# A change to a kernel

A Trainium2 kernel in raw Bass. Each change is traced through the code before it is run; then its result is given, and at the end why.

## The inputs

From the reference program:

~~~python
kernel_name = 'mk_vit_tower_cls_d1_tok_img1024_r4_d450f7'
~~~

The reference program's inputs, by name, type and shape:

~~~text
x: float32 [128, 3, 224, 224]
cls_tok: float32 [1, 1, 256]
L0_tok_W: float32 [256, 768]
L0_tok_b: float32 [256]
L0_attn_W_DQ: float32 [128, 16]
L0_attn_W_UQ: float32 [16, 128]
L0_attn_W_DKV: float32 [256, 16]
L0_attn_W_UKV: float32 [32, 256]
L0_attn_W_QR: float32 [64, 16]
L0_attn_W_KR: float32 [64, 16]
L0_attn_W_O: float32 [16, 16]
L0_attn_q_norm_w: float32 [16]
L0_attn_k_norm_w: float32 [16]
L0_ffn_cn_w1: float32 [256, 256]
L0_ffn_cn_b1: float32 [256]
L0_ffn_cn_w2: float32 [256, 128]
L0_ffn_cn_b2: float32 [128]
L0_ffn_cn_w3: float32 [128, 64]
L0_ffn_cn_b3: float32 [64]
L0_ffn_cn_w4: float32 [64, 1]
L0_ffn_cn_b4: float32 [1]
L0_ffn_gc_w1: float32 [256, 128]
L0_ffn_gc_b1: float32 [128]
L0_ffn_gc_w2: float32 [128, 64]
L0_ffn_gc_b2: float32 [64]
L0_ffn_gc_w3: float32 [64, 1]
L0_ffn_gc_b3: float32 [1]
L0_ffn_adaptive_range: float32 [1]
~~~

## The kernel

This version passes the check below. Parts that the changes do not touch are left out, as marked.

~~~python
from contextlib import ExitStack
import concourse.bass as bass
from concourse import mybir
F32 = mybir.dt.float32
BF16 = mybir.dt.bfloat16
F32R = mybir.dt.float32r
ALU = mybir.AluOpType
ACT = mybir.ActivationFunctionType
AX = mybir.AxisListType
P = 128
D = 256
FT = D // P
H = 16
HD = D // H
SLOT = 32
HG = H // 4
LN_EPS = 1e-5
RMS_EPS = 1.1920929e-07
NEG = -1e30
# ... lines 20 to 30 stand in the diff
    G1, G2 = a["gc_w1"].shape[1], a["gc_w2"].shape[1]
    N2 = 2 * T
    h1_dram = nc.dram_tensor("h1_scratch", (B, T, D), F32, kind="Internal").ap()
    ctx = ExitStack()
    with ctx:
        def sb(name, shape, dt=F32):
            return ctx.enter_context(nc.sbuf_tensor(name, shape, dt))
        def sem(name):
            return ctx.enter_context(nc.semaphore(name))
        ps = ctx.enter_context(nc.psum_tensor("ps", [P, 8, 512], F32))
        w_tok = sb("w_tok", [P, KT, D])
# ... lines 42 to 52 stand in the diff
        wuqT = sb("wuqT", [DL, HD])
        wdkv = sb("wdkv", [P, 2, HD])
        wukvT = sb("wukvT", [P, 2, 2 * HD])
        wqr = sb("wqr", [NR, HD])
        wkr = sb("wkr", [NR, HD])
        woT = sb("woT", [HD, HD])
        a_v = sb("a_v", [HD, HD])
        small = sb("small", [HD, 4, HD])
# ... lines 61 to 81 left out
        xb = sb("xb", [P, 2, KT, T])
# ... lines 83 to 86 left out
        ve = sb("ve", [P, 2, 1])
        rstd = sb("rstd", [P, 2, 1])
        hn = sb("hn", [P, 2, D])
        hnT = sb("hnT", [P, FT, T])
        qkv = sb("qkv", [P, 2, 2, 4, H, SLOT])
        sq = sb("sq", [P, 2, 2, H, HD])
# ... lines 93 to 105 stand in the diff
        hl = sb("hl", [P, 2, 2, 2, D])
        hk = sb("hk", [P, 2, 2, 2, D])
        st2 = sb("st2", [P, 2, 4, 6])
        mv2 = sb("mv2", [P, 2, 4, 2])
        ve2 = sb("ve2", [P, 2, 4])
        rstd2 = sb("rstd2", [P, 2, 4])
        hn2 = sb("hn2", [P, 2, 4, D])
        X = sb("X", [P, 2, FT, N2])
# ... lines 114 to 117 left out
        alpha = sb("alpha", [P, 2, 2])
        a1 = sb("a1", [P, 2, F1 // P, N2])
        a2 = sb("a2", [F2, 2, N2])
        a3 = sb("a3", [F3, 2, N2])
        th = sb("th", [P, 2, N2])
        cs = sb("cs", [P, 2, N2])
# ... lines 124 to 130 stand in the diff
        s_cp = sem("pool_constants")
        s_cv = sem("dve_constants")
        s_pw = sem("weight_products_ready")
        s_pwc = sem("weight_products_copied")
        x_loaded = [sem("x_loaded0"), sem("x_loaded1")]
        h1_stored = [sem("h1_stored0"), sem("h1_stored1")]
        tok_done = sem("tok_done")
        h_ready = sem("h_ready")
# ... lines 139 to 144 left out
        hnT_ready = sem("hnT_ready")
        qkv_done = sem("qkv_done")
        qkv_ready = sem("qkv_ready")
        sq_ready = sem("sq_ready")
        ss_ready = sem("ss_ready")
        ls_ready = sem("log_ready")
# ... lines 151 to 156 stand in the diff
        kT_ready = sem("kT_ready")
# ... lines 158 to 164 stand in the diff
        pv_done = sem("pv_done")
        ctx0_ready = sem("ctx0_ready")
        ctx1_ready = sem("ctx1_ready")
        ctx_transposed = sem("ctx_transposed")
        rden_done = sem("rden_done")
        att_ready = sem("att_ready")
# ... lines 171 to 181 left out
        cs_ready, u_ready = two("cs_ready"), two("u_ready")
        u1_ready, xd_ready, xp_ready = two("u1_ready"), two("x_dve"), two("x_pool")
        y_done, y_ready = two("y_transposed"), two("y_ready")
        block = ctx.enter_context(nc.Block())
        small_w = [
            (w_tok[:], a["w_tok"]),
# ... lines 188 to 193 stand in the diff
            (cn_w2[:], a["cn_w2"].rearrange("(t p) m -> p t m", p=P)),
            (cn_w3[:], a["cn_w3"]), (cn_w4[:], a["cn_w4"]),
            (cn_b1[:], a["cn_b1"]),
            (cn_b2[:], a["cn_b2"].rearrange("(p o) -> p o", o=1)),
            (cn_b3[:], a["cn_b3"].rearrange("(p o) -> p o", o=1)),
            (cn_b4[:, 0:1], a["cn_b4"].partition_broadcast(P)),
            (gc_w1[:], a["gc_w1"].rearrange("(t p) m -> p t m", p=P)),
            (gc_w2[:], a["gc_w2"]), (gc_w3[:], a["gc_w3"]),
            (gc_b1[:], a["gc_b1"].rearrange("(p o) -> p o", o=1)),
            (gc_b2[:], a["gc_b2"].rearrange("(p o) -> p o", o=1)),
# ... lines 204 to 212 stand in the diff
            with eng.Fori(0, B // 2 - 1) as i:
                step(i * 2 + 2, 0, True, True)
                step(i * 2 + 3, 1, True, True)
            step(B, 0, False, True)
        def later(m, n):
            return not isinstance(m, int) or m >= n
        @block.sync
# ... lines 220 to 228 stand in the diff
                sp.dma_start(xb[:, par, :, 1:T], a["x"][m]).then_inc(x_loaded[par], 16)
            def store_h1(m, par):
                sp.wait_ge(h1_ready, m * 2 + 1)
                sp.dma_start(h1_dram[m, 0:P, :], h1[:, par, 0, :]).then_inc(h1_stored[par], 16)
                sp.wait_ge(h1_ready, m * 2 + 2)
# ... lines 234 to 239 stand in the diff
            with sp.Fori(0, B // 2 - 1) as i:
                for par in range(2):
                    sp.wait_ge(tok_done, i * 4 + 2 * par + 2)
                    load_x(i * 2 + 2 + par, par)
                    store_h1(i * 2 + par, par)
            store_h1(B - 2, 0)
            store_h1(B - 1, 1)
            for par in range(2):
                sp.wait_ge(h1_stored[par], 16 * B)
            def load2(dst, i, c, s):
                for t in range(2):
                    src = h1_dram[:, t * P:t * P + TS[t], :].rearrange("(g n) p d -> g p n d", n=2)
                    sp.dma_start(dst[0:TS[t], c, t, :, :], src[i * 2 + c]).then_inc(s[c], 16)
# ... lines 253 to 255 left out
            def store_out(i, c):
                for t in range(2):
                    sp.wait_ge(y_ready[c], i * 2 + t + 1)
                    dst = out[:, t * P:t * P + TS[t], :].rearrange("(g n) p d -> g p n d", n=2)
                    sp.dma_start(dst[i * 2 + c], hk[0:TS[t], c, t, :, :]).then_inc(out_stored[c], 16)
            if B > 4:
                with sp.Fori(0, B // 4 - 1) as i:
                    for c in range(2):
                        sp.wait_ge(hn2_ready[c], i * 4 + 4)
                        load2(hl, i + 1, c, hl_loaded)
                    for c in range(2):
                        store_out(i, c)
                        sp.wait_ge(out_stored[c], i * 32 + 32)
# ... lines 269 to 271 left out
            for c in range(2):
                sp.wait_ge(out_stored[c], 32 * (B // 4))
        @block.gpsimd
        def _(pool):
            g = nc.gpsimd
            g.memset(ident[:], 0.0).then_inc(s_cp, 1)
            g.memset(mask0[:], 0.0).then_inc(s_cp, 1)
            g.memset(mask1[:], 0.0).then_inc(s_cp, 1)
            g.memset(sign[:], 1.0).then_inc(s_cp, 1)
            g.memset(power[:], -0.5).then_inc(s_cp, 1)
            g.memset(rms_eps[:], RMS_EPS).then_inc(s_cp, 1)
            pool.wait_ge(s_cp, 6)
            g.affine_select(out=ident[:], in_=ident[:], compare_op=ALU.not_equal, fill=1.0, base=0,
                            pattern=[[-1, P]], channel_multiplier=1).then_inc(s_cp, 1)
# ... lines 286 to 292 stand in the diff
                pool.wait_ge(semaphore, value).then_inc(pool_waits, 1)
            def norm(m, t):
                M = TS[t]
                n = m * 2 + t + 1
                wait(mv_ready, n)
                g.tensor_scalar(ve[:M, t, :], mv[:M, t, 1:2], LN_EPS, None, ALU.add).then_inc(ve_done, 1)
                pool.wait_ge(ve_done, n)
                g.tensor_tensor(rstd[:M, t, :], ve[:M, t, :], power[:M, 0:1], ALU.pow).then_inc(rstd_done, 1)
            def k_sum(m, par, t):
                M = TS[t]
                n = m * 2 + t + 1
                pool.wait_ge(qk_normed, n)
                k = qkv[:M, par, t, K, :, 0:HD]
                wk = wk_row[:M, :].rearrange("p (o d) -> p o d", o=1).to_broadcast([M, H, HD])
# ... lines 307 to 312 stand in the diff
                g.affine_select(out=v, in_=v, compare_op=ALU.is_ge, fill=0.0, base=0,
                                pattern=[[0, HG], [1, P]], channel_multiplier=-1).then_inc(m_done, 1)
                wait(e_done, m * 12 + 3 * i + 3)
                v = p1[:T1, i, :, :]
                g.affine_select(out=v, in_=v, compare_op=ALU.is_ge, fill=0.0, base=0,
                                pattern=[[0, HG], [1, T1]], channel_multiplier=-1).then_inc(m_done, 1)
            def residual(m, par):
                for t in range(2):
                    M = TS[t]
                    pool.wait_ge(att_ready, m * 2 + t + 1)
                    if later(m, 2):
                        pool.wait_ge(h1_stored[par], m * 16 - 16 * par)
                    g.tensor_tensor(h1[:M, par, t, :], h[:M, par, t, :], att[:M, t, :], ALU.add)\
                     .then_inc(h1_ready, 1)
            def step(n, par, new, old):
                if new:
                    norm(n, 0)
                    norm(n, 1)
                if old:
                    select(n - 1, 0)
                    select(n - 1, 1)
                if new:
                    k_sum(n, par, 0)
                if old:
# ... lines 337 to 345 stand in the diff
                for t in range(2):
                    M = TS[t]
                    wait(mv2_ready[c], i * 4 + 2 * t + 2)
                    g.tensor_scalar(ve2[:M, c, 2 * t:2 * t + 2], mv2[:M, c, 2 * t:2 * t + 2, 1], LN_EPS, None,
                                    ALU.add).then_inc(ve2_done[c], 1)
                    pool.wait_ge(ve2_done[c], i * 2 + t + 1)
# ... lines 352 to 354 left out
                    for n in range(2):
                        k = 2 * t + n
                        g.tensor_scalar(hn2[:M, c, k, :], hl[:M, c, t, n, :], mv2[:M, c, k, 0:1],
                                        rstd2[:M, c, k:k + 1], ALU.subtract, ALU.mult)\
                         .then_inc(hn2_ready[c], 1)
            def update_x1(i, c, cyc):
# ... lines 361 to 364 left out
                g.tensor_tensor(X[:, c, 1, :], X[:, c, 1, :], u1[:, c, :], ALU.subtract)\
# ... lines 366 to 375 left out
        def _(act):
            s = nc.scalar
            def copy(o, i_):
                return s.activation(o, i_, ACT.Copy)
            def exps(m, i):
# ... lines 381 to 390 stand in the diff
                a, b = t * P, t * P + TS[t]
                copy(hnT[:, :, a:b], ps[:, W[1 - t], 0:N2].rearrange("p (f n) -> p f n", f=FT)[:, :, a:b])\
                    .then_inc(hnT_ready, 1)
            def qkv_copy(m, par, t, f):
                M = TS[t]
                bank = ps[:M, WQ[t][f], :].rearrange("p (s h d) -> p s h d", s=4, d=HD)
                act.wait_ge(qkv_done, m * 4 + 2 * t + f + 1)
                s.activation(sq[:M, t, :, 8 * f:8 * f + 8, :], bank[:, Q:K + 1], ACT.Square).then_inc(sq_ready, 1)
                copy(qkv[:M, par, t, :, 8 * f:8 * f + 8, 0:HD], bank).then_inc(qkv_ready, 1)
            def rms(m, t):
                M = TS[t]
                n = m * 2 + t + 1
                act.wait_ge(ss_ready, n)
                s.activation(ls[:M, t, :], ss[:M, t, :], ACT.Ln, bias=rms_eps[:M, 0:1], scale=1.0 / HD)\
# ... lines 405 to 418 stand in the diff
                    .then_inc(ctx1_ready, 1)
            def step(n, par, new, old):
                if old:
                    qT_copy(n - 1)
                if new:
                    hnT_copy(n, 0)
                    qkv_copy(n, par, 0, 0)
                if old:
                    exps(n - 1, 0)
                if new:
                    qkv_copy(n, par, 0, 1)
                if old:
                    exps(n - 1, 1)
                if new:
                    rms(n, 0)
                    hnT_copy(n, 1)
                    qkv_copy(n, par, 1, 0)
                if old:
# ... lines 437 to 451 stand in the diff
                for f in range(FT):
                    act.wait_ge(x_done[c], i * 2 + f + 1)
                    copy(X[:, c, f, :], ps[:, 4 * c + f, 0:N2]).then_inc(x_ready[c], 1)
            def gnet(i, c):
                act.wait_ge(g_done[c], i * 3 + 1)
                s.activation(ga1[:, c, :], ps[:G1, 4 * c + 3, 0:2], ACT.Gelu, bias=gc_b1[:, 0:1],
                             scale=1.0 / T).then_inc(g_ready[c], 1)
# ... lines 459 to 462 left out
                s.activation(gth[:, c, :], ps[:, 4 * c + 3, 0:2], ACT.Tanh, bias=gc_b3[:, 1:2], scale=0.5)\
                 .then_inc(g_ready[c], 1)
            def layer(i, c, cyc, l):
                n = (i * CYCLES + cyc) * 5
                if l == 0:
                    for mt in range(2):
                        act.wait_ge(l_done[c], n + mt + 1)
                        s.activation(a1[:, c, mt, :], ps[:, 4 * c + mt, 0:N2], ACT.Gelu,
                                     bias=cn_b1[:, mt:mt + 1]).then_inc(l_ready[c], 1)
                elif l == 1:
                    act.wait_ge(l_done[c], n + 3)
                    s.activation(a2[:, c, :], ps[:, 4 * c + 2, 0:N2], ACT.Gelu, bias=cn_b2[:, 0:1])\
                     .then_inc(l_ready[c], 1)
                elif l == 2:
                    act.wait_ge(l_done[c], n + 4)
                    s.activation(a3[:, c, :], ps[:F3, 4 * c + 3, 0:N2], ACT.Gelu, bias=cn_b3[:, 0:1])\
                     .then_inc(l_ready[c], 1)
                else:
                    act.wait_ge(l_done[c], n + 5)
                    s.activation(th[:, c, :], ps[:, 4 * c + 2, 0:N2], ACT.Tanh, bias=cn_b4[:, 1:2], scale=0.5)\
# ... lines 483 to 488 left out
                for cyc in range(CYCLES):
                    for l in range(4):
                        for c in range(2):
                            layer(i, c, cyc, l)
        @block.vector
# ... lines 494 to 511 stand in the diff
            v.tensor_scalar(gc_b3[:, 1:2], gc_b3[:, 0:1], 0.5, None, ALU.mult)
            v.tensor_scalar(c_tf[:], sign[:], ar[:, 0:1], 0.3, ALU.mult, ALU.mult).then_inc(s_cv, 1)
            v.tensor_scalar(c_gf[:], sign[:], ar[:, 0:1], 0.7, ALU.mult, ALU.mult).then_inc(s_cv, 1)
            v.tensor_scalar(c_base[:], sign[:], 0.1, None, ALU.mult).then_inc(s_cv, 1)
            dve.wait_ge(s_pw, 4)
# ... lines 517 to 523 stand in the diff
                M = TS[t]
                dve.wait_ge(tok_done, m * 2 + t + 1)
                if later(m, 2):
                    dve.wait_ge(h1_ready, m * 2 + t - 3)
                v.tensor_tensor(h[:M, par, t, :], ps[:M, W[0], 0:D], tok_add[:M, t, :], ALU.add)\
                 .then_inc(h_ready, 1)
            def stats(m, par, t):
                M = TS[t]
                n = m * 2 + t + 1
                dve.wait_ge(h_ready, n)
                v.bn_stats(st[:M, t, :], h[:M, par, t, :]).then_inc(bn_done, 1)
                dve.wait_ge(bn_done, n).then_inc(dve_waits, 1)
                v.bn_aggr(mv[:M, t, :], st[:M, t, :]).then_inc(mv_ready, 1)
            def hn_apply(m, par, t):
                M = TS[t]
# ... lines 539 to 550 stand in the diff
                v.tensor_reduce(ss[:M, t, :], sq[:M, t].rearrange("p s h d -> p (s h) d"), AX.X, ALU.add)\
                 .then_inc(ss_ready, 1)
            def rms_mul(m, par, t):
                M = TS[t]
                dve.wait_ge(rs_ready, m * 2 + t + 1)
                qk = qkv[:M, par, t, Q:K + 1, :, 0:HD]
                r = rs[:M, t, :].rearrange("p (s h o) -> p s h o", s=2, o=1).to_broadcast([M, 2, H, HD])
                v.tensor_tensor(qk, qk, r, ALU.mult).then_inc(qk_normed, 1)
            def ctx0(m):
                dve.wait_ge(pv_done, m * 2 + 1)
# ... lines 561 to 571 stand in the diff
                    c = ps[:M, TT[t], :].rearrange("p (h d) -> p h d", d=SLOT)
                    dve.wait_ge(ctx_transposed, m * 2 + t + 1)
                    v.reciprocal(rden[:M, t, :], c[:, :, HD]).then_inc(rden_done, 1)
                    dve.wait_ge(rden_done, m * 2 + t + 1)
                    if later(m, 1):
                        dve.wait_ge(h1_ready, m * 2 + t - 1)
                    r = rden[:M, t, :].rearrange("p (h o) -> p h o", o=1).to_broadcast([M, H, HD])
                    v.tensor_tensor(att[:M, t, :].rearrange("p (h d) -> p h d", d=HD), c[:, :, 0:HD], r,
                                    ALU.mult).then_inc(att_ready, 1)
# ... lines 581 to 592 stand in the diff
                    embed(n, par, 0)
                    stats(n, par, 0)
                if old:
                    kT_copy(n - 1)
                if new:
                    hn_apply(n, par, 0)
                if old:
                    for i in range(3):
                        maxima(n - 1, i)
                if new:
                    embed(n, par, 1)
# ... lines 604 to 610 stand in the diff
                        rms_sum(n, t)
                        rms_mul(n, par, t)
                if old:
                    ctx0(n - 1)
                    attend(n - 1)
            images(dve, step)
            def stats2(i, c):
                for t in range(2):
                    M = TS[t]
# ... lines 620 to 625 left out
            def gsums(i, c):
                dve.wait_ge(x_ready[c], i * 2 + 2)
                v.tensor_reduce(gsum[:, c, :, :], X[:, c, :, :].rearrange("p f (n t) -> p (f n) t", t=T), AX.X,
                                ALU.add).then_inc(gsum_ready[c], 1)
            def alphas(i, c):
                dve.wait_ge(g_ready[c], i * 3 + 3)
                v.tensor_scalar(alpha[:, c, :], gth[:, c, :], c_gf[:, 0:1], c_base[:, 0:1], ALU.mult, ALU.add)\
                 .then_inc(alpha_ready[c], 1)
            def update(i, c, cyc):
# ... lines 635 to 637 left out
                v.tensor_scalar(cs[:, c, 0:T], th[:, c, 0:T], c_tf[:, 0:1], alpha[:, c, 0:1],
                                ALU.mult, ALU.add)
                v.tensor_scalar(cs[:, c, T:N2], th[:, c, T:N2], c_tf[:, 0:1], alpha[:, c, 1:2],
                                ALU.mult, ALU.add).then_inc(cs_ready[c], 1)
                dve.wait_ge(cs_ready[c], n)
                v.tensor_tensor(u0[:, c, :], X[:, c, 1, :], cs[:, c, :], ALU.mult).then_inc(u_ready[c], 1)
                v.tensor_tensor(u1[:, c, :], X[:, c, 0, :], cs[:, c, :], ALU.mult).then_inc(u1_ready[c], 1)
                dve.wait_ge(u_ready[c], n)
                dve.wait_ge(u1_ready[c], n)
                v.tensor_tensor(X[:, c, 0, :], X[:, c, 0, :], u0[:, c, :], ALU.add).then_inc(xd_ready[c], 1)
            def finish(i, c):
                dve.wait_ge(hk_loaded[c], i * 32 + 32)
                for t in range(2):
                    M = TS[t]
                    dve.wait_ge(y_done[c], i * 2 + t + 1)
                    y = hk[:M, c, t, :, :]
                    v.tensor_tensor(y, y, ps[:M, 4 * c + t, :].rearrange("p (n d) -> p n d", n=2), ALU.add)\
# ... lines 655 to 668 left out
        def _(pe):
            t_ = nc.tensor
            pe.wait_ge(s_w, N_W)
            t_.matmul(ps[:HD, 0, 0:HD], wdq[:], wuqT[:], start=True, stop=True).then_inc(s_pw, 1)
            for c in range(2):
                mm = t_.matmul(ps[:HD, 1, 0:HD], wdkv[:, c, :], wukvT[:, c, 0:HD], start=c == 0, stop=c == 1)
            mm.then_inc(s_pw, 1)
            for c in range(2):
                mm = t_.matmul(ps[:HD, 2, 0:HD], wukvT[:, c, HD:2 * HD], wdkv[:, c, :], start=c == 0, stop=c == 1)
            mm.then_inc(s_pw, 1)
# ... lines 679 to 689 stand in the diff
                    mm = t_.matmul(ps[:M, W[0], 0:D], xb[:, par, k, t * P:t * P + M], w_tok[:, k, :],
# ... lines 691 to 703 stand in the diff
                pe.wait_ge(hn_ready, m * 2 + t + 1)
                for f in range(FT):
                    mm = t_.transpose(ps[:, W[1 - t], f * T + t * P:f * T + t * P + M],
                                      hn[:M, t, f * P:f * P + P], ident[:M, :M])
                mm.then_inc(hnT_done, 1)
            def project(m, t, f):
                M = TS[t]
# ... lines 711 to 733 stand in the diff
                for j2 in range(2):
# ... lines 735 to 755 stand in the diff
                for j in range(4):
# ... lines 757 to 780 stand in the diff
                if new:
# ... lines 782 to 797 stand in the diff
                    pe.wait_ge(h_ready, n * 2 + 1)
                for i in range(4):
                    if old:
                        scores(o, i)
                    if new and i < 3:
                        tok(n, par, 1, range(i * KT // 3, (i + 1) * KT // 3))
                if new:
# ... lines 805 to 812 stand in the diff
                    pe.wait_ge(h_ready, n * 2 + 2)
# ... lines 814 to 820 stand in the diff
                if old:
                    scoresT(o, 1)
                if new:
                    pe.wait_ge(qkv_ready, n * 4 + 1)
                    hn_transpose(n, 1)
# ... lines 826 to 828 left out
                if old:
                    scoresT(o, 2)
                if new:
                    project(n, 1, 1)
                if old:
                    scoresT(o, 3)
                    if new:
                        pe.wait_ge(qkv_ready, n * 4 + 4)
                    pv(o, opar, 0)
                    pv(o, opar, 1)
# ... lines 839 to 843 left out
            def x_transpose(i, c):
                for f in range(FT):
                    for t in range(2):
                        M = TS[t]
                        if f == 0:
                            pe.wait_ge(hn2_ready[c], i * 4 + 2 * t + 2)
                        for n in range(2):
                            mm = t_.transpose(ps[:, 4 * c + f, n * T + t * P:n * T + t * P + M],
                                              hn2[:M, c, 2 * t + n, f * P:f * P + P], ident[:M, :M])
                    mm.then_inc(x_done[c], 1)
            def gnet(i, c):
                b = 4 * c + 3
                pe.wait_ge(gsum_ready[c], i + 1)
                for f in range(FT):
                    mm = t_.matmul(ps[:G1, b, 0:2], gc_w1[:, f, :], gsum[:, c, f, :], start=f == 0, stop=f == FT - 1)
                mm.then_inc(g_done[c], 1)
                pe.wait_ge(g_ready[c], i * 3 + 1)
                t_.matmul(ps[:G2, b, 0:2], gc_w2[:], ga1[:, c, :], start=True, stop=True).then_inc(g_done[c], 1)
                pe.wait_ge(g_ready[c], i * 3 + 2)
                t_.matmul(ps[:, b, 0:2], gc_w3r[:], ga2[:, c, :], start=True, stop=True).then_inc(g_done[c], 1)
            def layer(i, c, cyc, l):
                n = (i * CYCLES + cyc) * 5
                if l == 0:
                    for mt in range(2):
# ... lines 868 to 872 left out
                        for f in range(FT):
                            mm = t_.matmul(ps[:, 4 * c + mt, 0:N2], cn_w1[:, f, mt * P:mt * P + P], X[:, c, f, :],
                                           start=f == 0, stop=f == FT - 1)
                        mm.then_inc(l_done[c], 1)
                elif l == 1:
                    for f in range(2):
                        pe.wait_ge(l_ready[c], n + f + 1)
                        mm = t_.matmul(ps[:, 4 * c + 2, 0:N2], cn_w2[:, f, :], a1[:, c, f, :], start=f == 0, stop=f == 1)
                    mm.then_inc(l_done[c], 1)
                elif l == 2:
# ... lines 883 to 885 left out
                    t_.matmul(ps[:F3, 4 * c + 3, 0:N2], cn_w3[:], a2[:, c, :], start=True, stop=True)\
                      .then_inc(l_done[c], 1)
                else:
                    pe.wait_ge(l_ready[c], n + 4)
                    t_.matmul(ps[:, 4 * c + 2, 0:N2], cn_w4r[:], a3[:, c, :], start=True, stop=True)\
                      .then_inc(l_done[c], 1)
            def y_transpose(i, c):
                pe.wait_ge(xd_ready[c], i * CYCLES + CYCLES)
                pe.wait_ge(xp_ready[c], i * CYCLES + CYCLES)
                for t in range(2):
                    M = TS[t]
                    for n in range(2):
                        for f in range(FT):
                            mm = t_.transpose(ps[:M, 4 * c + t, n * D + f * P:n * D + f * P + P],
                                              X[:, c, f, n * T + t * P:n * T + t * P + M], ident[:, :])
                    mm.then_inc(y_done[c], 1)
# ... lines 902 to 919 left out
def kernel(**inputs):
# ... lines 921 to 927 left out
    S = 16
    gh, gw = Hh // S, Ww // S
    KT = C * S * S // P
    patches = x.reshape(B, C, gh, S, gw, S).transpose(0, 1, 3, 5, 2, 4).reshape(B, KT, P, gh * gw)
    w = lay("tok_W")
    arrays = {
        "x": patches.transpose(0, 2, 1, 3),
        "cls": np.asarray(inputs["cls_tok"]).reshape(1, D),
        "w_tok": w.T.reshape(KT, P, D).transpose(1, 0, 2),
# ... lines 937 to 941 left out
        "wq": lay("attn_q_norm_w"), "wk": lay("attn_k_norm_w"), "ar": lay("ffn_adaptive_range"),
# ... lines 943 to 958 left out
~~~

## The check

Each version is built for the chip and then run in the instruction-level simulator with its race detector on. The run must end, and the outputs must be finite and agree with the reference within bounds. A version can fail by a data race, a semaphore race, a deadlock, NaN or inf, wrong values, a read of memory that it has not written, or a refusal by the build. The simulator fills memory that was never written with NaN and refuses most reads of bytes that still belong to an earlier tile.

## Change 1, to the kernel above

~~~diff
--- before.py
+++ after.py
@@ -20,11 +20,17 @@
 CYCLES = 3
 LN_EXP_SET = 6
 Q, K, V, R = range(4)
+def head(i, k):
+    half = P // 2
+    j, g = 4 * (i // 2) + k, i % 2
+    return slice(half * g, half * g + half), j, 2 * j + g
 def build(nc, a, out):
     B, _, KT, NP = a["x"].shape
     T = NP + 1
     TS = [P, T - P]
     T1 = TS[1]
+    TE = T + T % 2
+    E1 = TE - P
     DL = a["wdq"].shape[0]
     NR = a["wqr"].shape[0]
     F1, F2, F3 = a["cn_w1"].shape[1], a["cn_w2"].shape[1], a["cn_w3"].shape[1]
@@ -42,11 +48,12 @@
         tok_add = sb("tok_add", [P, 2, D])
         w_qkv = sb("w_qkv", [P, 4, 8, HD])
         wk_row = sb("wk_row", [P, HD])
-        wq_col = sb("wq_col", [P, 1])
+        wq_row = sb("wq_row", [P, HD])
         ident = sb("ident", [P, P])
         ident_b = sb("ident_b", [P, P], BF16)
+        ident_r = sb("ident_r", [P, P], F32R)
         mask0 = sb("mask0", [P, 4, P], BF16)
-        mask1 = sb("mask1", [P, 2, T1 + 1], BF16)
+        mask1 = sb("mask1", [P, 2, E1], BF16)
         rms_eps = sb("rms_eps", [P, 1])
         power = sb("power", [P, 2 * H])
         wdq = sb("wdq", [DL, HD])
@@ -93,13 +100,14 @@
         ss = sb("ss", [P, 2, 2 * H])
         ls = sb("ls", [P, 2, 2 * H])
         rs = sb("rs", [P, 2, 2 * H])
-        qT = sb("qT", [P, HG, T])
-        kT = sb("kT", [P, HG, T])
-        qR = sb("qR", [P, HG, T + 1], F32R)
-        kR = sb("kR", [P, HG, T + 1], F32R)
-        mx = sb("mx", [P, 2, H, SLOT])
-        p0 = sb("p0", [P, 4, HG, T])
-        p1 = sb("p1", [P, 4, HG, T1])
+        q2 = sb("q2", [P, 2, H, 4, HD], F32R)
+        k2 = sb("k2", [P, 2, H, 4, HD], F32R)
+        qT = sb("qT", [P, H // 2, TE], F32R)
+        kT = sb("kT", [P, H // 2, TE], F32R)
+        mx = sb("mx", [P, 2, H])
+        mxT = sb("mxT", [P, TE], F32R)
+        p0 = sb("p0", [P, 4, 4, T])
+        p1 = sb("p1", [P, 4, 4, T1])
         ctxT = sb("ctxT", [P, HG, T])
         rden = sb("rden", [P, 2, H])
         att = sb("att", [P, 2, D])
@@ -124,7 +132,8 @@
         u0 = sb("u0", [P, 2, N2])
         u1 = sb("u1", [P, 2, N2])
         SA, SB, TT, TK, W = 0, (1, 2), (3, 4), 5, (6, 7)
-        KB = (TK, W[1])
+        QB = (TT[0], TT[1], TK, W[1])
+        KB = (SA, SB[0], SB[1], TT[0])
         WQ = ((W[0], W[1]), (W[1], W[0]))
         s_w = sem("weights_loaded")
         s_blk = sem("qkv_blocks_loaded")
@@ -151,6 +160,11 @@
         rs_ready = sem("rs_ready")
         qk_normed = sem("qk_normed")
         kw_done = sem("kw_done")
+        q_high = sem("q_high_parts")
+        k_high = sem("k_high_parts")
+        q2_ready = sem("q2_ready")
+        k2_ready = sem("k2_ready")
+        mxT_ready = sem("mxT_ready")
         k_ready = sem("k_ready")
         qk_transposed = sem("qk_transposed")
         qT_ready = sem("qT_ready")
@@ -158,7 +172,6 @@
         s_done = sem("scores_done")
         s_max = sem("scores_max")
         mx_transposed = sem("mx_transposed")
-        mx_added = sem("mx_added")
         t_done = sem("scoresT_done")
         e_done = sem("exp_done")
         m_done = sem("masked")
@@ -188,6 +201,7 @@
             (tok_add[:, 0, :], a["tok_b"].partition_broadcast(P)),
             (tok_add[:, 1, :], a["tok_b"].partition_broadcast(P)),
             (wk_row[:], a["wk"].partition_broadcast(P)),
+            (wq_row[:], a["wq"].partition_broadcast(P)),
             (wdq[:], a["wdq"]), (wuqT[:], a["wuqT"]), (wdkv[:], a["wdkv"]), (wukvT[:], a["wukvT"]),
             (wqr[:], a["wqr"]), (wkr[:], a["wkr"]), (woT[:], a["woT"]),
             (cn_w1[:], a["cn_w1"].rearrange("(t p) m -> p t m", p=P)),
@@ -204,9 +218,8 @@
             (gc_b3[:, 0:1], a["gc_b3"].partition_broadcast(P)),
             (ar[:], a["ar"].partition_broadcast(P)),
         ]
-        small_q = [(wq_col[SLOT * i:SLOT * i + HD, :], a["wq"].rearrange("(p o) -> p o", o=1))
-                   for i in range(4)]
-        N_W = 16 * (len(small_w) + len(small_q) + 1)
+        N_CV = 14
+        N_W = 16 * (len(small_w) + 1)
         def images(eng, step):
             step(0, 0, True, False)
             step(1, 1, True, True)
@@ -220,9 +233,6 @@
         def _(sp):
             for dst, src in small_w:
                 sp.dma_start(dst, src).then_inc(s_w, 16)
-            sp.wait_ge(s_cv, 2)
-            for dst, src in small_q:
-                sp.dma_start(dst, src).then_inc(s_w, 16)
             sp.wait_ge(s_w, N_W - 16)
             sp.dma_start(tok_add[0:1, 0, :], a["cls"]).then_inc(s_w, 16)
             def load_x(m, par):
@@ -234,6 +244,7 @@
                 sp.dma_start(h1_dram[m, P:T, :], h1[0:T1, par, 1, :]).then_inc(h1_stored[par], 16)
             load_x(0, 0)
             load_x(1, 1)
+            sp.wait_ge(s_cv, 1)
             sp.wait_ge(s_pwc, 5)
             for n in range(8):
                 sp.dma_start(w_qkv[HD * n:HD * n + HD, :, n, :], small[:, :, :]).then_inc(s_blk, 16)
@@ -286,7 +297,7 @@
             g.affine_select(out=mask0[:], in_=mask0[:], compare_op=ALU.is_ge, fill=NEG, base=0,
                             pattern=[[0, 4], [-1, P]], channel_multiplier=1).then_inc(s_cp, 1)
             g.affine_select(out=mask1[:], in_=mask1[:], compare_op=ALU.is_ge, fill=NEG, base=0,
-                            pattern=[[0, 2], [-1, T1 + 1]], channel_multiplier=1).then_inc(s_cp, 1)
+                            pattern=[[0, 2], [-1, E1]], channel_multiplier=1).then_inc(s_cp, 1)
             g.affine_select(out=sign[:], in_=sign[:], compare_op=ALU.is_ge, fill=-1.0, base=P // 2 - 1,
                             pattern=[[0, 1]], channel_multiplier=-1).then_inc(s_cp, 1)
             def wait(semaphore, value):
@@ -307,6 +318,15 @@
                 g.tensor_tensor(k, k, wk, ALU.mult).then_inc(kw_done, 1)
                 pool.wait_ge(kw_done, n)
                 g.tensor_tensor(k, k, qkv[:M, par, t, R, :, 0:HD], ALU.add).then_inc(k_ready, 1)
+            def low_parts(m, par, t):
+                M = TS[t]
+                n = m * 2 + t + 1
+                pool.wait_ge(q_high, n)
+                g.tensor_tensor(q2[:M, t, :, 1, :], qkv[:M, par, t, Q, :, 0:HD], q2[:M, t, :, 0, :].bitcast(F32),
+                                ALU.subtract).then_inc(q2_ready, 1)
+                pool.wait_ge(k_high, n)
+                g.tensor_tensor(k2[:M, t, :, 2, :], qkv[:M, par, t, K, :, 0:HD], k2[:M, t, :, 0, :].bitcast(F32),
+                                ALU.subtract).then_inc(k2_ready, 1)
             def select(m, i):
                 wait(e_done, m * 12 + 3 * i + 2)
                 v = p0[:, i, :, 0:P]
@@ -337,9 +357,12 @@
                     select(n - 1, 2)
                     select(n - 1, 3)
                 if new:
+                    low_parts(n, par, 0)
                     k_sum(n, par, 1)
                 if old:
                     residual(n - 1, 1 - par)
+                if new:
+                    low_parts(n, par, 1)
             pool.wait_ge(s_w, N_W)
             images(pool, step)
             def norm2(i, c):
@@ -381,10 +404,10 @@
                 for jj in range(2):
                     act.wait_ge(t_done, m * 12 + 3 * i + jj + 1)
                     s.activation(p0[:, i, 2 * jj:2 * jj + 2, :],
-                                 ps[:, TT[jj], 0:N2].rearrange("p (a b) -> p a b", b=T),
+                                 ps[:, TT[jj], 0:2 * TE].rearrange("p (a b) -> p a b", b=TE)[:, :, 0:T],
                                  ACT.Exp).then_inc(e_done, 1)
                 act.wait_ge(t_done, m * 12 + 3 * i + 3)
-                s.activation(p1[:T1, i, :, :], ps[:T1, TK, 0:4 * T1].rearrange("p (a b) -> p a b", b=T1),
+                s.activation(p1[:T1, i, :, :], ps[:T1, TK, 0:4 * E1].rearrange("p (a b) -> p a b", b=E1)[:, :, 0:T1],
                              ACT.Exp).then_inc(e_done, 1)
             def hnT_copy(m, t):
                 act.wait_ge(hnT_done, m * 2 + t + 1)
@@ -405,14 +428,19 @@
                  .then_inc(ls_ready, 1)
                 act.wait_ge(ls_ready, n)
                 s.activation(rs[:M, t, :], ls[:M, t, :], ACT.Exp, scale=-0.5).then_inc(rs_ready, 1)
+            def high_parts(m, par, t):
+                M = TS[t]
+                n = m * 2 + t + 1
+                for src, dst, normed, high in ((Q, q2[:M, t, :, 0:3:2, :], qk_normed, q_high),
+                                               (K, k2[:M, t, :, 0:2, :], k_ready, k_high)):
+                    act.wait_ge(normed, n)
+                    x_ = qkv[:M, par, t, src, :, 0:HD].rearrange("p h (o d) -> p h o d", o=1)
+                    copy(dst, x_.to_broadcast([M, H, 2, HD])).then_inc(high, 1)
             def qT_copy(m):
-                for jj in range(2):
-                    act.wait_ge(qk_transposed, m * 4 + jj + 1)
-                    v = ps[:, TT[jj], 0:N2].rearrange("p (a b) -> p a b", b=T)
-                    s.activation(qR[:, 2 * jj:2 * jj + 2, 0:T], v, ACT.Copy, scale=wq_col[:, 0:1])\
-                     .then_inc(qT_ready, 1)
-                    s.activation(qT[:, 2 * jj:2 * jj + 2, :], v, ACT.Copy, scale=wq_col[:, 0:1])\
-                     .then_inc(qT_ready, 1)
+                for b in range(4):
+                    act.wait_ge(qk_transposed, m * 8 + b + 1)
+                    copy(qT[:, 2 * b:2 * b + 2, :], ps[:, QB[b], 0:2 * TE].rearrange("p (a b) -> p a b", b=TE))\
+                        .then_inc(qT_ready, 1)
             def ctx1(m):
                 act.wait_ge(pv_done, m * 2 + 2)
                 copy(ctxT[:, 2:4, :], ps[:, W[0], 0:N2].rearrange("p (a b) -> p a b", b=T))\
@@ -437,15 +465,19 @@
                     exps(n - 1, 2)
                 if new:
                     qkv_copy(n, par, 1, 1)
+                if new:
+                    high_parts(n, par, 0)
                 if old:
                     exps(n - 1, 3)
                 if new:
                     rms(n, 1)
                 if old:
                     ctx1(n - 1)
+                if new:
+                    high_parts(n, par, 1)
             s.add_instruction(mybir.InstLoadActFuncSet(name=nc.get_next_instruction_name(), ins=[], outs=[],
                                                        engine=s.engine, act_func_set_id=LN_EXP_SET))
-            act.wait_ge(s_cv, 12)
+            act.wait_ge(s_cv, N_CV)
             act.wait_ge(s_cp, 10)
             images(act, step)
             def x_copy(i, c):
@@ -494,18 +526,20 @@
         def _(dve):
             v = nc.vector
             v.memset(w_qkv[:], 0.0).then_inc(s_cv, 1)
-            v.memset(wq_col[:], 0.0).then_inc(s_cv, 1)
-            v.memset(mx[:], 0.0).then_inc(s_cv, 1)
             v.memset(qkv[:], 0.0).then_inc(s_cv, 1)
             v.memset(xb[:, :, :, 0:1], 0.0).then_inc(s_cv, 1)
-            v.memset(kR[:, :, T:T + 1].bitcast(F32), 0.0).then_inc(s_cv, 1)
-            dve.wait_ge(s_cv, 4)
-            v.memset(qkv[:, :, :, K:V + 1, :, HD:HD + 1].rearrange("p a t s h o -> p (a t) (s h) o"), 1.0)\
-             .then_inc(s_cv, 1)
+            v.memset(mxT[:].bitcast(F32), 0.0).then_inc(s_cv, 1)
+            v.memset(q2[:].bitcast(F32), 0.0).then_inc(s_cv, 1)
+            v.memset(k2[:].bitcast(F32), 0.0).then_inc(s_cv, 1)
+            dve.wait_ge(s_cv, 2)
+            v.memset(qkv[:, :, :, V, :, HD:HD + 1].rearrange("p a t h o -> p (a t) h o"), 1.0).then_inc(s_cv, 1)
             dve.wait_ge(s_w, N_W)
-            v.tensor_scalar(wq_col[:], wq_col[:], float(HD) ** -0.5, None, ALU.mult).then_inc(s_cv, 1)
+            v.tensor_scalar(wq_row[:], wq_row[:], float(HD) ** -0.5, None, ALU.mult).then_inc(s_cv, 1)
+            dve.wait_ge(s_cv, 8)
+            v.tensor_tensor(wk_row[:], wk_row[:], wq_row[:], ALU.mult).then_inc(s_cv, 1)
             dve.wait_ge(s_cp, 10)
             v.tensor_copy(ident_b[:], ident[:]).then_inc(s_cv, 1)
+            v.tensor_copy(ident_r[:], ident[:]).then_inc(s_cv, 1)
             v.tensor_copy(cn_w4r[:], cn_w4[:, 0:1].to_broadcast([F3, P]))
             v.tensor_copy(gc_w3r[:], gc_w3[:, 0:1].to_broadcast([G2, P]))
             v.tensor_scalar(cn_b4[:, 1:2], cn_b4[:, 0:1], 0.5, None, ALU.mult)
@@ -517,7 +551,7 @@
             v.tensor_copy(small[:, Q, :], ps[:HD, 0, 0:HD]).then_inc(s_pwc, 1)
             v.tensor_copy(small[:, K, :], ps[:HD, 1, 0:HD]).then_inc(s_pwc, 1)
             v.tensor_copy(a_v[:], ps[:HD, 2, 0:HD]).then_inc(s_pwc, 1)
-            v.tensor_copy(small[:, R, :], ps[:HD, 3, 0:HD]).then_inc(s_pwc, 1)
+            v.tensor_tensor(small[:, R, :], ps[:HD, 3, 0:HD], wq_row[:HD, :], ALU.mult).then_inc(s_pwc, 1)
             dve.wait_ge(s_pw, 5)
             v.tensor_copy(small[:, V, :], ps[:HD, 4, 0:HD]).then_inc(s_pwc, 1)
             def embed(m, par, t):
@@ -539,12 +573,9 @@
                 dve.wait_ge(rstd_done, m * 2 + t + 1)
                 v.tensor_scalar(hn[:M, t, :], h[:M, par, t, :], mv[:M, t, 0:1], rstd[:M, t, :],
                                 ALU.subtract, ALU.mult).then_inc(hn_ready, 1)
-            def add_max(m):
-                for jj in range(2):
-                    dve.wait_ge(mx_transposed, m * 2 + jj + 1)
-                    q = qT[:, 2 * jj:2 * jj + 2, :]
-                    v.tensor_tensor(q, q, ps[:, TT[jj], 0:N2].rearrange("p (a b) -> p a b", b=T), ALU.add)\
-                     .then_inc(mx_added, 1)
+            def mxT_copy(m):
+                dve.wait_ge(mx_transposed, m + 1)
+                v.tensor_copy(mxT[:H, 0:T], ps[:H, TT[0], 0:T]).then_inc(mxT_ready, 1)
             def rms_sum(m, t):
                 M = TS[t]
                 dve.wait_ge(sq_ready, m * 4 + 2 * t + 2)
@@ -561,11 +592,10 @@
                 v.tensor_copy(ctxT[:, 0:2, :], ps[:, W[1], 0:N2].rearrange("p (a b) -> p a b", b=T))\
                  .then_inc(ctx0_ready, 1)
             def kT_copy(m):
-                for jj in range(2):
-                    dve.wait_ge(qk_transposed, m * 4 + 3 + jj)
-                    src = ps[:, KB[jj], 0:N2].rearrange("p (a b) -> p a b", b=T)
-                    v.tensor_copy(kR[:, 2 * jj:2 * jj + 2, 0:T], src).then_inc(kT_ready, 1)
-                    v.tensor_copy(kT[:, 2 * jj:2 * jj + 2, :], src).then_inc(kT_ready, 1)
+                for b in range(4):
+                    dve.wait_ge(qk_transposed, m * 8 + 5 + b)
+                    v.tensor_copy(kT[:, 2 * b:2 * b + 2, :], ps[:, KB[b], 0:2 * TE].rearrange("p (a b) -> p a b", b=TE))\
+                     .then_inc(kT_ready, 1)
             def attend(m):
                 for t in range(2):
                     M = TS[t]
@@ -581,12 +611,12 @@
             def maxima(m, i):
                 n = m * 12 + 3 * i
                 dve.wait_ge(s_done, n + 1)
-                v.tensor_reduce(mx[:, 0, i:H:4, HD], ps[:, SA, :].rearrange("p (a b) -> p a b", b=P),
+                v.tensor_reduce(mx[:, 0, head(i, 0)[2]:head(i, 3)[2] + 1:2], ps[:, SA, :].rearrange("p (a b) -> p a b", b=P),
                                 AX.X, ALU.max, negate=True).then_inc(s_max, 1)
                 for jj in range(2):
                     dve.wait_ge(s_done, n + 2 + jj)
-                    v.tensor_reduce(mx[:T1, 1, i + 8 * jj:i + 8 * jj + 5:4, HD],
-                                    ps[:T1, SB[jj], 0:2 * (T + 1)].rearrange("p (a b) -> p a b", b=T + 1),
+                    v.tensor_reduce(mx[:T1, 1, head(i, 2 * jj)[2]:head(i, 2 * jj + 1)[2] + 1:2],
+                                    ps[:T1, SB[jj], 0:2 * TE].rearrange("p (a b) -> p a b", b=TE),
                                     AX.X, ALU.max, negate=True).then_inc(s_max, 1)
             def step(n, par, new, old):
                 if new:
@@ -604,7 +634,7 @@
                     stats(n, par, 1)
                 if old:
                     maxima(n - 1, 3)
-                    add_max(n - 1)
+                    mxT_copy(n - 1)
                 if new:
                     hn_apply(n, par, 1)
                     for t in range(2):
@@ -679,11 +709,9 @@
             t_.matmul(ps[:HD, 3, 0:HD], wkr[:], wqr[:], start=True, stop=True).then_inc(s_pw, 1)
             pe.wait_ge(s_pwc, 3)
             t_.matmul(ps[:HD, 4, 0:HD], a_v[:], woT[:], start=True, stop=True).then_inc(s_pw, 1)
-            pe.wait_ge(s_cv, 12)
+            pe.wait_ge(s_cv, N_CV)
             pe.wait_ge(s_pwc, 5)
             pe.wait_ge(s_cp, 10)
-            def bank(b, n, width):
-                return ps[:, b, 0:n * width].rearrange("p (a b) -> p a b", b=width)
             def tok(m, par, t, ks=None):
                 M = TS[t]
                 for k in range(KT) if ks is None else ks:
@@ -691,13 +719,10 @@
                                    start=k == 0, stop=k == KT - 1)
                 if ks is None or KT - 1 in ks:
                     mm.then_inc(tok_done, 1)
-            def mxT(m, jj):
-                for j2 in range(2):
-                    j = 2 * jj + j2
-                    for t in range(2):
-                        M = TS[t]
-                        mm = t_.transpose(ps[:, TT[jj], j2 * T + t * P:j2 * T + t * P + M],
-                                          mx[:M, t, 4 * j:4 * j + 4, :].rearrange("p h d -> p (h d)"), ident[:M, :M])
+            def mx_transpose(m):
+                for t in range(2):
+                    M = TS[t]
+                    mm = t_.transpose(ps[:H, TT[0], t * P:t * P + M], mx[:M, t, :], ident[:M, :M])
                 mm.then_inc(mx_transposed, 1)
             def hn_transpose(m, t):
                 M = TS[t]
@@ -711,23 +736,27 @@
                 t_.matmul(ps[:M, WQ[t][f], :], hnT[:, f, t * P:t * P + M],
                           w_qkv[:].rearrange("p s h d -> p (s h d)"), start=True, stop=True).then_inc(qkv_done, 1)
             def scoresT(m, i):
-                rows = slice(SLOT * i, SLOT * i + SLOT)
                 n = m * 12 + 3 * i
                 again = i > 0 or later(m, 1)
+                def bank(b, ks, width, keys, queries):
+                    M = keys.stop - keys.start
+                    for x_, k in enumerate(ks):
+                        rows, j, h = head(i, k)
+                        t_.matmul(ps[:M, b, x_ * width:x_ * width + width], kT[rows, j, keys], qT[rows, j, queries],
+                                  start=x_ == 0, stop=False)
+                    for x_, k in enumerate(ks):
+                        rows, j, h = head(i, k)
+                        mm = t_.matmul(ps[:M, b, x_ * width:x_ * width + width],
+                                       ident_r[:, h:h + 1].to_broadcast([P, M]), mxT[:, queries],
+                                       start=False, stop=k == ks[-1])
+                    mm.then_inc(t_done, 1)
                 for jj in range(2):
                     if again:
                         pe.wait_ge(e_done, n - 2 + jj)
-                    for j2 in range(2):
-                        j = 2 * jj + j2
-                        mm = t_.matmul(ps[:, TT[jj], j2 * T:j2 * T + T], kT[rows, j, 0:P], qT[rows, j, :],
-                                       start=True, stop=True)
-                    mm.then_inc(t_done, 1)
+                    bank(TT[jj], (2 * jj, 2 * jj + 1), TE, slice(0, P), slice(0, TE))
                 if again:
                     pe.wait_ge(e_done, n)
-                for j in range(4):
-                    mm = t_.matmul(ps[:T1, TK, j * T1:j * T1 + T1], kT[rows, j, P:T], qT[rows, j, P:T],
-                                   start=True, stop=True)
-                mm.then_inc(t_done, 1)
+                bank(TK, range(4), E1, slice(P, T), slice(P, TE))
             def pv(m, par, jj):
                 if jj == 0:
                     pe.wait_ge(m_done, m * 8 + 8)
@@ -735,21 +764,22 @@
                     j = 2 * jj + j2
                     for i in range(4):
                         t_.matmul(ps[SLOT * i:SLOT * i + SLOT, W[1 - jj], j2 * T:j2 * T + T],
-                                  qkv[:, par, 0, V, 4 * j + i, :], p0[:, i, j, :], start=True, stop=False,
+                                  qkv[:, par, 0, V, 4 * j + i, :], p0[:, j // 2 * 2 + i % 2, (4 * j + i) % 8 // 2, :], start=True, stop=False,
                                   tile_position=(0, SLOT * i))
                     for i in range(4):
                         mm = t_.matmul(ps[SLOT * i:SLOT * i + SLOT, W[1 - jj], j2 * T + P:j2 * T + T],
-                                       qkv[:T1, par, 1, V, 4 * j + i, :], p1[:T1, i, j, :], start=False, stop=True,
+                                       qkv[:T1, par, 1, V, 4 * j + i, :], p1[:T1, j // 2 * 2 + i % 2, (4 * j + i) % 8 // 2, :], start=False, stop=True,
                                        tile_position=(0, SLOT * i))
                 mm.then_inc(pv_done, 1)
-            def qk_transpose(m, par, slot, jj):
-                bank = TT[jj] if slot == Q else KB[jj]
+            def qk_transpose(x2, banks, b):
                 for j2 in range(2):
-                    j = 2 * jj + j2
+                    h = 2 * (2 * b + j2)
                     for t in range(2):
                         M = TS[t]
-                        mm = t_.transpose(ps[:, bank, j2 * T + t * P:j2 * T + t * P + M],
-                                          qkv[:M, par, t, slot, 4 * j:4 * j + 4, :], ident[:M, :M])
+                        ME = (P, E1)[t]
+                        mm = t_.matmul(ps[:, banks[b], j2 * TE + t * P:j2 * TE + t * P + ME],
+                                       x2[:M, t, h:h + 2, :, :].rearrange("p h s d -> p (h s d)"),
+                                       ident_r[:M, :ME], start=True, stop=True)
                 mm.then_inc(qk_transposed, 1)
             def ctx_transpose(m, t):
                 M = TS[t]
@@ -757,24 +787,23 @@
                     mm = t_.transpose(ps[:M, TT[t], j * P:j * P + P], ctxT[:, j, t * P:t * P + M], ident[:, :])
                 mm.then_inc(ctx_transposed, 1)
             def scores(m, i):
-                rows = slice(SLOT * i, SLOT * i + SLOT)
                 n = m * 12 + 3 * i
-                again = i > 0 or later(m, 1)
-                if again:
+                if i > 0:
                     pe.wait_ge(s_max, n - 2)
-                for j in range(4):
-                    t_.matmul(ps[:, SA, j * P:j * P + P], qR[rows, j, 0:P], kR[rows, j, 0:P],
-                              start=j == 0, stop=False)
+                for k in range(4):
+                    rows, j, h = head(i, k)
+                    t_.matmul(ps[:, SA, k * P:k * P + P], qT[rows, j, 0:P], kT[rows, j, 0:P],
+                              start=k == 0, stop=False)
                 t_.matmul(ps[:, SA, :], ident_b[:], mask0[:].rearrange("p a b -> p (a b)"), start=False, stop=True)\
                   .then_inc(s_done, 1)
                 for jj in range(2):
-                    if again:
+                    if i > 0:
                         pe.wait_ge(s_max, n - 1 + jj)
-                    bank = ps[:T1, SB[jj], 0:2 * (T + 1)].rearrange("p (a b) -> p a b", b=T + 1)
-                    for j2 in range(2):
-                        t_.matmul(bank[:, j2, :], qR[rows, 2 * jj + j2, P:T], kR[rows, 2 * jj + j2, :],
-                                  start=j2 == 0, stop=False)
-                    t_.matmul(bank[:, :, P:T + 1], ident_b[:T1, :T1], mask1[:T1], start=False, stop=True)\
+                    bank = ps[:T1, SB[jj], 0:2 * TE].rearrange("p (a b) -> p a b", b=TE)
+                    for x_ in range(2):
+                        rows, j, h = head(i, 2 * jj + x_)
+                        t_.matmul(bank[:, x_, :], qT[rows, j, P:T], kT[rows, j, :], start=x_ == 0, stop=False)
+                    t_.matmul(bank[:, :, P:TE], ident_b[:T1, :T1], mask1[:T1], start=False, stop=True)\
                       .then_inc(s_done, 1)
             def step(n, par, new, old):
                 o, opar = n - 1, 1 - par
@@ -782,16 +811,22 @@
                     pe.wait_ge(x_loaded[par], n * 8 + 16 - 8 * par)
                     if later(n, 1):
                         pe.wait_ge(qkv_ready, n * 4)
-                    tok(n, par, 0)
+                    tok(n, par, 0, range(0, KT // 2))
                 if old:
                     if later(o, 1):
                         pe.wait_ge(att_ready, o * 2)
-                    pe.wait_ge(qk_normed, o * 2 + 2)
-                    qk_transpose(o, opar, Q, 0)
-                    qk_transpose(o, opar, Q, 1)
-                    pe.wait_ge(k_ready, o * 2 + 2)
-                    qk_transpose(o, opar, K, 0)
-                    qk_transpose(o, opar, K, 1)
+                        pe.wait_ge(s_max, o * 12)
+                    pe.wait_ge(q2_ready, o * 2 + 2)
+                    for b in range(4):
+                        qk_transpose(q2, QB, b)
+                    pe.wait_ge(k2_ready, o * 2 + 2)
+                    for b in range(4):
+                        if KB[b] in QB:
+                            pe.wait_ge(qT_ready, o * 4 + QB.index(KB[b]) + 1)
+                        qk_transpose(k2, KB, b)
+                if new:
+                    tok(n, par, 0, range(KT // 2, KT))
+                if old:
                     pe.wait_ge(qT_ready, o * 4 + 4)
                     pe.wait_ge(kT_ready, o * 4 + 4)
                 if new:
@@ -805,8 +840,7 @@
                     hn_transpose(n, 0)
                 if old:
                     pe.wait_ge(s_max, o * 12 + 12)
-                    mxT(o, 0)
-                    mxT(o, 1)
+                    mx_transpose(o)
                 if new:
                     if not old:
                         pe.wait_ge(s_blk, 128)
@@ -814,7 +848,7 @@
                     pe.wait_ge(hnT_ready, n * 2 + 1)
                     project(n, 0, 0)
                 if old:
-                    pe.wait_ge(mx_added, o * 2 + 2)
+                    pe.wait_ge(mxT_ready, o + 1)
                     scoresT(o, 0)
                 if new:
                     project(n, 0, 1)
~~~

### Trace

1. The hunks in order.
- `head(i, k)`: partition half `64*g`, column `j`, head `2j+g`. Adds `TE`, `E1`.
- SBUF: adds `wq_row`, `ident_r`, F32R `q2`/`k2` [P,2,H,4,HD], F32R `qT`/`kT` [P,8,TE], `mx`, `mxT`. Removes `wq_col`, `qR`, `kR`.
- Banks: `QB` = (3,4,5,7), `KB` = (0,1,2,3).
- Semaphores: adds `q_high`, `k_high`, `q2_ready`, `k2_ready`, `mxT_ready`. Removes `mx_added`.
- SP: `wq_row` load, `N_W`, `N_CV = 14`; the `s_cv >= 2` wait is replaced by `s_cv >= 1` before the `w_qkv` DMAs.
- Pool: mask1 width, `low_parts`.
- ACT: `exps` strides, `high_parts`, four-bank `qT_copy`.
- DVE: new preamble, `mxT_copy`, four-bank `kT_copy`, `maxima` indices.
- PE: `mx_transpose`, `scoresT` with the max added by matmul, `pv` indices, `qk_transpose` as matmul, `scores`, `step` with `tok` split in two.

2. Counts. `s_cv`: seven memsets (1 to 7), the `wq_row` scale (8), `wk_row` (9), `ident_b`, `ident_r` (11), then `c_tf`, `c_gf`, `c_base` (14), matching `N_CV`. `N_W`: `small_w` plus cls, and SP waits `N_W - 16`, which agrees. `qk_transposed`: 8 per image; ACT waits m*8+1..4 and DVE m*8+5..8. `qT_ready` and `kT_ready` are 4 per image, as PE waits. `mx_transposed` and `mxT_ready` are 1 per image. `q_high`, `k_high`, `q2_ready`, `k2_ready` are 2 per image.

3. Preamble. Is `wq_row` read before its scale lands? `dve.wait_ge(s_cv, 8)` precedes the `wk_row` product, and also the later `small[:, R, :]` read. `w_qkv` memset is increment 1, and SP waits for it. Does Pool read `wk_row` after DVE rewrites it? `k_sum(0)` waits `qk_normed`, which DVE raises later in its queue than the `wk_row` product, so it is ordered.

4. Deadlock. In step n, ACT `high_parts(n,0)` needs `qk_normed` 2n+1 and `k_ready` 2n+1. DVE `rms_mul(n,0)` needs `rms(n,0)`, earlier on ACT. `rms_sum(n,0)` needs `qkv_copy(n,0,1)`, also earlier. Pool `k_sum(n,0)` follows `select(n-1,1)`, whose exps come earlier on ACT. Pool `select(n-1,3)` needs `exps(n-1,3)`, after `high_parts(n,0)`, which needs nothing later on Pool. `high_parts(n,1)` needs `k_sum(n,1)`, after `low_parts(n,0)`, whose waits are met already. `residual` needs `attend`, which needs `ctx1`, issued before `high_parts(n,1)`. The printed waits form no cycle.

5. `q2`, `k2` have no parity. Can `high_parts(n,0)` overwrite `q2` while `qk_transpose` of n-1 reads it? It follows `exps(n-1,2)`, which waited `t_done` from later matmuls. The Trainium skill, "TensorE: Matmul & The Clock Gate", states that matmuls complete in program order, so that wait closes it. `low_parts` hangs on `q_high`/`k_high` behind it. PE reads after `q2_ready`/`k2_ready` o*2+2. Slot 3 keeps the memset zero.

6. PSUM banks in the new PE step.
- QB 3, 4: last read by `attend(o-1)`, covered by `att_ready >= o*2`.
- QB 5: last read by `exps(o-1,3)`, behind `m_done` before `pv(o-1)`.
- QB 7: last read by `ctx0(o-1)`, which precedes `attend(o-1)` on DVE; also by `qkv_copy(o,1,0)`, covered by `qkv_ready >= n*4`.
- KB 0, 1, 2: read by `maxima(o-1)`, covered by `s_max >= o*12`.
- KB 3: waits `qT_ready >= o*4+1`. ACT then reads banks 4, 5, 7 while PE writes 0 to 3, which are distinct.
- `scores(o,0)` loses its `s_max` wait; it now follows `kT_ready >= o*4+4` and the wait `s_max >= o*12`.
- `mx_transpose` into bank 3 follows `kT_ready`. `scoresT(o,0)` overwrites bank 3 after `mxT_ready`.
- Bank 7 after `qT_copy`: `hn_transpose(n,0)` follows `qT_ready >= o*4+4`.

7. The split `tok` group in bank 6. The interleaved `start=True` matmuls target banks 0 to 5 and 7. The Trainium skill, "PSUM — Partial Sum Buffer", says a first matmul clears written-bits only in its own bank, so bank 6 keeps accumulating. For n=0 both halves run adjacent, and `tok_done` rises in the half holding KT-1. The wait that frees bank 6 from `ctx1` is not altered by the split in the printed lines; the `ctx_transpose` waits are left out.

8. `scoresT` accumulation. In bank `TT[jj]`: x_=0 has `start=True` and clears the bank, x_=1 overwrites on clear bits, and the two max matmuls add on set bits. For TK, M=T1, all matmuls cover the same quadrants. Within each `bank` call `i` is fixed, so its score matmuls use one row half (64 rows); the max matmuls use all 128 rows into the same bank. The same page warns of a collision for different row tiles of one tiling mode writing one bank × quadrant. Here the 64-row matmul and the 128-row one share rows and are not two tiles of one mode. The Trainium skill does not say more on this mix, so a residual risk remains.

9. Unwritten reads. `qk_transpose` for t=1 writes `ME = E1` columns, so bank columns cover TE per j2 and the copies read written PSUM. The extra column is `ident_r[:T1, T1]`, which is zero, so pad q and k are 0. In `scores`, the pad key has index T1 above every row and gets NEG from mask1. `mxT` rows 16..127 and column T hold the memset zero. `mxT_copy(o)` overwriting `mxT` follows `mx_transposed`, issued after `scoresT(o-1)`. `mx` is no longer memset, but `maxima` writes all heads: i=0 gives 0,2,4,6; i=1 gives 1,3,5,7; i=2 gives 8..14 even; i=3 gives 9..15 odd. For t=1, rows `:T1` are written and read.

10. Values. q slots are [hi, lo, hi, 0] and k slots [hi, hi, lo, 0], so the dot is hi·hi + lo·hi + hi·lo. In `qk_transpose`, b and j2 give h = 2j with j = 2b+j2; partitions 0..63 hold head 2j and 64..127 hold head 2j+1, matching `head`. The scale `wq*HD^-0.5` moves onto k: `wk_row` takes it, and `small[d, R, e]` is multiplied along output column e. The score sum q·wq·s·(k·wk + r) is unchanged. In `pv`, head hh = 4j+i maps to group 2*(hh//8) + hh%2 = `j//2*2 + i%2` and slot `hh%8//2`. Head 13 gives group 3, slot 2, and `head(3,2)` gives j=6, h=13. The max rounded to F32R is one constant per query and head across all keys, so it cancels in the softmax ratio.

11. Build. Banks: 2*TE and 4*E1 grow by at most 4 columns over N2 and 4*T1; with T=197 they are 396 and 280, under 512. T itself is not printed. F32R moving widths TE, P, E1 and the column offsets are even. Broadcast stationary `ident_r[:, h:h+1]` has a zero step, and Pool writes F32R; the Trainium skill does not say whether the builder accepts these. SBUF: `q2`+`k2` add 16 KiB and `qT`/`kT` replace four buffers of equal total, while `mx` shrinks about 4 KiB. The total cannot be formed, since lines are left out.

12. No printed line yields a certain fault. Open risks are the zero-step F32R stationary, the SBUF total and the mixed row sizes in `scoresT`. The riskiest new access is the K transpose into bank 3 while ACT copies Q from it, closed by `pe.wait_ge(qT_ready, o * 4 + QB.index(KB[b]) + 1)`. The forecast is a pass.

Verdict before the run: it passes the check (chance of passing: 57 in 100).

### Result

The version passed the check.

## Why change 1 passed

A near version failed with a data race:

~~~text
PsumBankConflict: PSUM bank conflict (core 0): PE WRITE(ps) and the earlier PE WRITE(ps) both use PSUM bank 0, partitions 0-31, and nothing orders them: the earlier instruction is PE instruction #66 and engine PE is only synchronized with PE instructions through #65. PSUM collision: two Tensor Engine matmuls from different row tiles (stationary operands at SBUF partitions 0 and 64, tiling mode 64x128) write the same PSUM bank quadrant (partitions 0-127 and 0-127) without ordering. The PE array runs different row tiles of one tiling mode concurrently; on trn2 this is NRT error 1004 (PSUM_COLLISION) at 4 or more fp32 columns per matmul and silently wrong sums at 1-2 columns.
[cut]
~~~

From that version to this one (the hunks that bear on the fault; 5 others are left out):

~~~diff
--- before.py
+++ after.py
@@ -21,4 +21,8 @@
 LN_EXP_SET = 6
 Q, K, V, R = range(4)
+def head(i, k):
+    half = P // 2
+    j, g = 4 * (i // 2) + k, i % 2
+    return slice(half * g, half * g + half), j, 2 * j + g
 def build(nc, a, out):
     B, _, KT, NP = a["x"].shape
@@ -732,25 +736,26 @@
                 t_.matmul(ps[:M, WQ[t][f], :], hnT[:, f, t * P:t * P + M],
                           w_qkv[:].rearrange("p s h d -> p (s h d)"), start=True, stop=True).then_inc(qkv_done, 1)
-            def heads(i):
-                for n in range(4):
-                    yield n, slice(P // 2 * (n % 2), P // 2 * (n % 2) + P // 2), 2 * i + n // 2, 4 * i + n
             def scoresT(m, i):
                 n = m * 12 + 3 * i
                 again = i > 0 or later(m, 1)
-                def head(dst, rows, j, h, keys, queries):
-                    t_.matmul(dst, kT[rows, j, keys], qT[rows, j, queries], start=True, stop=False)
-                    return t_.matmul(dst, ident_r[0:H, h:h + 1].to_broadcast([H, keys.stop - keys.start]),
-                                     mxT[:, queries], start=False, stop=True)
-                for k, rows, j, h in heads(i):
-                    if again and k % 2 == 0:
-                        pe.wait_ge(e_done, n - 2 + k // 2)
-                    mm = head(ps[:, TT[k // 2], k % 2 * TE:k % 2 * TE + TE], rows, j, h, slice(0, P), slice(0, TE))
-                    if k % 2:
-                        mm.then_inc(t_done, 1)
+                def bank(b, ks, width, keys, queries):
+                    M = keys.stop - keys.start
+                    for x_, k in enumerate(ks):
+                        rows, j, h = head(i, k)
+                        t_.matmul(ps[:M, b, x_ * width:x_ * width + width], kT[rows, j, keys], qT[rows, j, queries],
+                                  start=x_ == 0, stop=False)
+                    for x_, k in enumerate(ks):
+                        rows, j, h = head(i, k)
+                        mm = t_.matmul(ps[:M, b, x_ * width:x_ * width + width],
+                                       ident_r[:, h:h + 1].to_broadcast([P, M]), mxT[:, queries],
+                                       start=False, stop=k == ks[-1])
+                    mm.then_inc(t_done, 1)
+                for jj in range(2):
+                    if again:
+                        pe.wait_ge(e_done, n - 2 + jj)
+                    bank(TT[jj], (2 * jj, 2 * jj + 1), TE, slice(0, P), slice(0, TE))
                 if again:
                     pe.wait_ge(e_done, n)
-                for k, rows, j, h in heads(i):
-                    mm = head(ps[:T1, TK, k * E1:k * E1 + E1], rows, j, h, slice(P, T), slice(P, TE))
-                mm.then_inc(t_done, 1)
+                bank(TK, range(4), E1, slice(P, T), slice(P, TE))
             def pv(m, par, jj):
                 if jj == 0:
@@ -784,20 +789,21 @@
             def scores(m, i):
                 n = m * 12 + 3 * i
-                again = i > 0
-                if again:
+                if i > 0:
                     pe.wait_ge(s_max, n - 2)
-                for k, rows, j, h in heads(i):
+                for k in range(4):
+                    rows, j, h = head(i, k)
                     t_.matmul(ps[:, SA, k * P:k * P + P], qT[rows, j, 0:P], kT[rows, j, 0:P],
                               start=k == 0, stop=False)
                 t_.matmul(ps[:, SA, :], ident_b[:], mask0[:].rearrange("p a b -> p (a b)"), start=False, stop=True)\
                   .then_inc(s_done, 1)
-                for k, rows, j, h in heads(i):
-                    if again and k % 2 == 0:
-                        pe.wait_ge(s_max, n - 1 + k // 2)
-                    bank = ps[:T1, SB[k // 2], 0:2 * TE].rearrange("p (a b) -> p a b", b=TE)
-                    t_.matmul(bank[:, k % 2, :], qT[rows, j, P:T], kT[rows, j, :], start=k % 2 == 0, stop=False)
-                    if k % 2:
-                        t_.matmul(bank[:, :, P:TE], ident_b[:T1, :T1], mask1[:T1], start=False, stop=True)\
-                          .then_inc(s_done, 1)
+                for jj in range(2):
+                    if i > 0:
+                        pe.wait_ge(s_max, n - 1 + jj)
+                    bank = ps[:T1, SB[jj], 0:2 * TE].rearrange("p (a b) -> p a b", b=TE)
+                    for x_ in range(2):
+                        rows, j, h = head(i, 2 * jj + x_)
+                        t_.matmul(bank[:, x_, :], qT[rows, j, P:T], kT[rows, j, :], start=x_ == 0, stop=False)
+                    t_.matmul(bank[:, :, P:TE], ident_b[:T1, :T1], mask1[:T1], start=False, stop=True)\
+                      .then_inc(s_done, 1)
             def step(n, par, new, old):
                 o, opar = n - 1, 1 - par
~~~

The weakest place is the set of 64-row score matmuls that share a PSUM bank. `qT` and `kT` hold two heads per column, at partitions 0 and 64. The rule comes from the message and from the Trainium skill, "PSUM — Partial Sum Buffer", which agree: different row tiles of one tiling mode must not write one bank quadrant unordered.

`j, g = 4 * (i // 2) + k, i % 2` keeps this right. The half depends on `i` alone, so the four matmuls into `ps[:, SA, k * P:k * P + P]` use one row tile. The half changes only with `i`, and each bank is behind a wait when it does: for `i` > 0 the `s_max` waits in `scores` (`n - 2` for bank `SA`, `n - 1 + jj` for the `SB` banks), for `i` = 0 of a later image `pe.wait_ge(s_max, o * 12)` in `step`, and the `e_done` waits in `scoresT`.

The near version's `heads(i)` took the half from `n % 2`, so `k` = 0 and 1 wrote `SA` = 0 back to back from partitions 0 and 64. That likely is the pair #66 and its successor: bank 0, mode 64x128, output partitions 0-127. The message names no lines.

The earlier kernel was protected the same way: `rows = slice(SLOT * i, SLOT * i + SLOT)` was fixed within a call.

The 64-row and 128-row matmuls mixed in one bank passed the simulator; on the chip, not run.

The trace in hindsight. Step 8 decided it: fixed `i` means one row half per bank. It showed this for `scoresT` only and never for `scores` and bank 0, where the near version failed.

Step 11 is false in "replace four buffers of equal total": at its assumed T=197 the old four hold 2·4·197 + 2·4·198 = 3160 elements, the new two 2·8·198 = 3168.

Step 7 rested on left-out `ctx_transpose` waits; step 11 guessed T.

The pass settles the SBUF total, the builder's acceptance of the zero-step F32R stationary and of Pool's F32R writes, and, for the simulator only, the mixed row sizes.

To carry over. When a change packs several heads into partition halves of a matmul operand, list the start partition of every partial-row matmul that writes each PSUM bank. Check that, for matmuls of one tiling mode on one quadrant of the bank, it stays the same, or that a wait that covers the earlier matmul or an explicit drain stands wherever it changes.
